# A change to a kernel

A Trainium2 kernel in Tile. Each change is traced through the code before it is run; then its result is given, and at the end why.

## The inputs

The reference program's inputs, by name, type and shape:

~~~text
x: float32 [6250, 128]
src: int32 [206250]
dst: int32 [206250]
edge_attr_128: float32 [206250, 128]
edge_attr_4: float32 [206250, 4]
edge_attr_8: float32 [206250, 8]
L0_gnn_W_l: float32 [128, 128]
L0_gnn_b_l: float32 [128]
L0_gnn_W_r: float32 [128, 128]
L0_gnn_b_r: float32 [128]
L0_gnn_W_e: float32 [128, 128]
L0_gnn_att: float32 [8, 16]
L0_gnn_b_att: float32 [128]
L0_gnn_W1: float32 [128, 512]
L0_gnn_b1: float32 [512]
L0_gnn_W2: float32 [512, 128]
L0_gnn_b2: float32 [128]
L0_gnn_g1: float32 [128]
L0_gnn_be1: float32 [128]
L0_gnn_g2: float32 [128]
L0_gnn_be2: float32 [128]
L1_gnn_W1_0e: float32 [32, 64]
L1_gnn_W1_1o: float32 [32, 64]
L1_gnn_W_mlp1: float32 [8, 64]
L1_gnn_W_mlp2: float32 [64, 64]
L1_gnn_Wp_00: float32 [64, 32]
L1_gnn_Wp_01: float32 [64, 32]
L1_gnn_Wp_10: float32 [64, 32]
L1_gnn_Wp_11: float32 [64, 32]
L1_gnn_W2_0e: float32 [64, 32]
L1_gnn_W2_1o: float32 [64, 32]
~~~

## The kernel

This version passes the check below. Parts that the changes do not touch are left out, as marked.

~~~python
import math
from contextlib import ExitStack
import concourse.bass as bass
import concourse.tile as tile
from concourse import mybir
from concourse._compat import with_exitstack
F32 = mybir.dt.float32
BF16 = mybir.dt.bfloat16
I32 = mybir.dt.int32
AF = mybir.ActivationFunctionType
OP = mybir.AluOpType
PSUM = bass.MemoryType.PSUM
DRAM = bass.MemoryType.DRAM
P = 128
D = 128
CH = 512
SUB = CH // P
LO = 64
# ... lines 19 to 26 left out
TU = 6
UE = TU * P
W = 32
H = 8
O = D // H
OW = O + 1
ZW = H * OW
G = 2
# ... lines 35 to 40 left out
def fast_sizes(n_nodes, n_edges):
    nt = -(-n_edges // P)
    nu = -(-nt // TU)
    up = -(-nu // P) * P
    return nu, up, -(-(n_nodes + 1) // P) * P
def fast_plan(n, e):
    nu, _, np_ = fast_sizes(n, e)
    nb = np_ // P
    cuts = [0, *range((nb - 1) % G or G, nb, G), nb]
    groups = [(b, c - b) for b, c in zip(cuts, cuts[1:])]
    done, need = [], [0] * nu
    for b, g in groups:
        q = min((b + g) * P / n, 1.0)
        u = min(nu - 1, int((q * e + SPREAD * math.sqrt(e * q * (1 - q))) / UE + 0.5))
        done.append(u)
# ... lines 56 to 58 left out
    left = nu - sum(head + tail)
    rest = (left % U,) if left % U else ()
    batches, u, end = [], 0, -2
    for m in head + rest + (U,) * (left // U) + tail:
        u += m
        end = max(u - 1, end + 2)
        batches.append((u - m, m, end))
    return groups, done, need, batches
END = object()
class Queue:
# ... lines 69 to 72 left out
    def step(self, u):
        n = len(self.groups)
        while self.next < min(n, self.first + self.lanes) and self.turns[self.next] <= u:
# ... lines 76 to 79 left out
        while self.first in self.ended:
            self.first += 1
    def rest(self):
        while self.first < len(self.groups):
            self.step(math.inf)
class Fast:
    def __init__(self, ctx, tc, n_nodes, n_edges, a, out):
# ... lines 87 to 90 left out
        self.NX = self.NP + W
        self.NT = self.NU * TU
# ... lines 93 to 99 left out
    def floats(self, pool, dx):
        df = pool.tile([P, UE + 2], F32, name="df")
        self.nc.scalar.activation(df, dx, AF.Copy)
        return df
    def prologue(self):
# ... lines 105 to 108 left out
        self.attb = keep.tile([P, TU // 2 * H, O], F32, name="fattb")
# ... lines 110 to 113 left out
        with tc.tile_pool(name="pro", bufs=1) as pro, tc.tile_pool(name="prow", bufs=3) as prow, \
                tc.tile_pool(name="prop", bufs=1, space=PSUM) as prop, tc.manual_schedule():
# ... lines 116 to 130 left out
            for j, df in enumerate([self.floats(prow, dx) for dx in dxs]):
# ... lines 132 to 137 left out
            nc.vector.tensor_scalar(bad[:, 2], bad[:, 2], float(W), None, op0=OP.is_ge)
# ... lines 139 to 147 left out
            for k in range(TU // 2):
                nc.vector.tensor_scalar(self.attb[:, k * H:(k + 1) * H], att.rearrange("p (h o) -> p h o", o=O),
                                        0.8, None, op0=OP.mult)
            nc.vector.tensor_scalar(att, att, 0.2, None, op0=OP.mult)
            for t, v in ((self.w3, pr), (self.b2, pb)):
                m = t.shape[1]
                hv = v.rearrange("p m (h o) -> p m h o", o=O)
                for i in range(m):
                    nc.vector.tensor_copy(t[:, i].rearrange("p (h o) -> p h o", o=OW)[:, :, :O], hv[:, i])
                nc.vector.tensor_mul(v, v, att[:, None, :].to_broadcast([P, m, D]))
                for i in range(m):
                    nc.vector.tensor_reduce(
                        t[:, i].rearrange("p (h o) -> p h o", o=OW)[:, :, O], hv[:, i],
                        axis=mybir.AxisListType.X, op=OP.add)
    def tables(self, acc, xlp):
        tc, nc, a, NU, UP, NP, NB, NX, NT = (
            self.tc, self.nc, self.a, self.NU, self.UP, self.NP, self.NB, self.NX, self.NT)
        J = UP // P
        keep, dram = self.fast, self.dram
        self.XL = dram.tile([NP, ZW], F32, name="fXL")
        self.XR = dram.tile([NX, 3, ZW], BF16, name="fXR")
        self.LB = dram.tile([UP, UE], BF16, name="fLB")
        self.NBG = dram.tile([UP, UE + 1], BF16, name="fNBG")
        self.HBG = dram.tile([UP, UE], BF16, name="fHBG")
        self.FEAT = dram.tile([NP, D], F32, name="fFEAT")
        self.BASE = dram.tile([NP, D], F32, name="fBASE")
        self.eps = keep.tile([P, 1], F32, name="feps")
        self.zero = keep.tile([P, 1, 1], F32, name="fzero")
        self.l = keep.tile([P, NU, TU], F32, name="fl")
        cst = keep.tile([P, a["consts"].shape[1]], F32, name="fcst")
        o = 0
        def c(w, rows=P):
            nonlocal o
# ... lines 181 to 187 stand in the diff
        with tc.tile_pool(name="tb1", bufs=1) as t1, tc.tile_pool(name="tb2", bufs=2) as t2, \
                tc.tile_pool(name="tbp", bufs=4, space=PSUM) as tp, \
                tc.tile_pool(name="trp", bufs=2, space=PSUM) as rp:
            xgs = []
            for u in range(min(RAW, NU)):
                xg = t1.tile([P, TU, D], F32, name="xg", bufs=RAW)
                for t in range(TU):
                    self.gather(xg[:, t, :], a["x"], u, t)
                xgs.append(xg)
            xts = []
            for i in range(0, NB, C):
                g = min(C, NB - i)
                xt = t1.tile([P, C * P], F32, name="xt", bufs=-(-NB // C))
                (nc.scalar if i else nc.sync).dma_start(xt[:, :g * P], a["xt"][:, i * P:(i + g) * P])
                xts += [xt[:, k * P:(k + 1) * P] for k in range(g)]
            nc.sync.dma_start(cst, a["consts"])
            rb = t1.tile([P, NU], I32, name="rb")
            nc.sync.dma_start(rb, raw(a["r0"], 0, [[0, P], [1, NU]]))
            nc.vector.memset(self.eps, 1e-5)
            nc.vector.memset(self.zero, 0.0)
            one = t1.tile([1, P], F32, name="one")
            nc.vector.memset(one, 1.0)
            def project(rows, which, bias=False):
                y = tp.tile([P, B, ZW], F32, name="y")
                g = len(rows)
                if bias:
                    nc.tensor.matmul(y[:, :g], one, self.b2[:1, which:which + 1].to_broadcast([1, g, ZW]),
                                     start=True, stop=False)
                for k, r in enumerate(rows):
                    nc.tensor.matmul(y[:, k], r, self.w3[:, which], start=not bias, stop=not bias or k == g - 1)
                return y[:, :g]
            def biased(to, y):
                nc.vector.tensor_add(to, y, self.b2[:, :1].to_broadcast([P, y.shape[1], ZW]))
# ... lines 221 to 237 left out
            nc.scalar.activation(acc, self.zero.to_broadcast([P, 2, NX]), AF.Copy)
# ... lines 239 to 248 left out
            for u, xg in enumerate(xgs):
                xgt = t1.tile([P, UE + 1], F32, name="cf")
                for t0 in range(0, TU, 3):
                    ps = rp.tile([P, 3 * P], F32, name="x")
                    for t in range(t0, t0 + 3):
                        nc.tensor.transpose(ps[:, (t - t0) * P:(t - t0 + 1) * P], xg[:, t], self.ident)
                    nc.scalar.activation(xgt[:, t0 * P:(t0 + 3) * P], ps, AF.Copy)
                xls[u] = xlp.tile([P, TU, ZW], F32, name="xl")
                for t in range(0, TU, B):
                    biased(xls[u][:, t:t + B], project([xgt[:, k * P:(k + 1) * P] for k in range(t, t + B)], 0))
            def parts(i):
# ... lines 260 to 263 left out
                nc.scalar.activation(pt[:, :, 0], y, AF.Copy)
                yield
                nc.vector.tensor_sub(tb, y, pt[:, :, 0])
                nc.scalar.activation(pt[:, :, 1], tb, AF.Copy)
# ... lines 268 to 271 left out
            def places(u):
                m = min(P, NU - u)
                dt = t1.tile([P, UE + 2], I32, name="dt")[:, :m * TU]
                nc.scalar.dma_start(dt, a["dstt"][:, u * TU:(u + m) * TU])
                for _ in range(WAIT):
                    yield
                nc.vector.tensor_tensor(self.l[:, u:u + m], dt.rearrange("p (u t) -> p u t", t=TU),
                                        rf[:, u:u + m, None].to_broadcast([P, m, TU]), op=OP.subtract)
            rf = t1.tile([P, NU], F32, name="rf")
            nc.vector.tensor_copy(rf, rb)
            zb = t1.tile([W, 3, ZW], BF16, name="zb")
            nc.vector.memset(zb, 0.0)
            nc.sync.dma_start(self.XR[NP:], zb)
            def orders():
                for j in range(1, J):
                    dx = self.edges(t1, j, nc.scalar)
                    for _ in range(WAIT):
                        yield
                    yield from order(j, dx)
            def all_places():
                for u in range(0, NU, P):
                    yield from places(u)
            rest = [orders(), all_places()]
            pieces = [parts(i) for i in range(0, NB, B)]
            n = len(pieces) + 2
            for k in range(n):
                for i in (k, k - 1, k - 2):
                    if 0 <= i < len(pieces):
                        next(pieces[i])
                for r in rest:
                    next(r, None)
            for r in rest:
                for _ in r:
                    pass
        return xls
    def gather(self, to, table, u, t):
        g = u * TU + t
        self.nc.gpsimd.indirect_dma_start(
            out=to, out_offset=None, in_=table,
            in_offset=bass.IndirectOffsetOnAxis(ap=self.src[:, g:g + 1], axis=0))
    def one_hot(self, pool, u):
        oh = pool.tile([P, TU, W], F32, name="oh")
        self.nc.vector.tensor_tensor(
            oh, self.l[:, u, :, None].to_broadcast([P, TU, W]),
            self.iota[:, None, :].to_broadcast([P, TU, W]), op=OP.is_equal)
        return oh
    def attention(self, acc, xlp, xls):
        tc, nc, a, NU = self.tc, self.nc, self.a, self.NU
        with ExitStack() as st:
            def pool(n, b, **k):
                return st.enter_context(tc.tile_pool(name=n, bufs=b, **k))
            ld, wk, b1, b2 = pool("ld", 3), pool("wk", 2), pool("b1", 1), pool("b2", 2)
            zp, mp, xp = pool("zp", 3, space=PSUM), pool("mp", 2, space=PSUM), pool("xp", 1, space=PSUM)
            last = b1.tile([H, 1], F32, name="last0")
            nc.vector.memset(last, -BIG)
            of = {u: (b, u - v) for b, (v, m, _) in enumerate(self.batches) for u in range(v, v + m)}
            ohs, eas, zs, prs, lgs, ms, sbs, nds = {}, {}, {}, {}, {}, {}, {}, {}
            ws = {"last": (H, last)}
            def load(u):
                if u >= RAW:
                    xls[u] = xlp.tile([P, TU, ZW], F32, name="xl")
                    for t in range(TU):
                        self.gather(xls[u][:, t, :], self.XL, u, t)
                ea = ld.tile([P, UE], F32, name="ea")
                nc.sync.dma_start(ea, a["eat"][u])
                lb = ld.tile([3 * W, UE], BF16, name="lb")
                nc.sync.dma_start(lb, raw(self.LB, u * UE, [[0, 3 * W], [1, UE]]))
                r = nc.sync.value_load(self.r0[0:1, u:u + 1], min_val=0, max_val=self.n)
                xr = ld.tile([3 * W, ZW], BF16, name="xr")
                for i in range(3):
                    nc.sync.dma_start(xr[i * W:(i + 1) * W], self.XR[bass.ds(r, W), i, :])
                eas[u] = ea, lb, xr
            def places(u):
                oht = ohs[u] = wk.tile([3 * W, UE], BF16, name="oht")
                nc.vector.tensor_scalar(oht, eas[u][1], self.i96[:3 * W], None, op0=OP.is_equal)
            def terms(u, half):
                ea, _, xr = eas[u]
                xl, oht = xls[u], ohs[u]
# ... lines 350 to 355 left out
                if half == 0:
                    nc.tensor.matmul(z, self.ident, xl[:, :3, :].rearrange("p t f -> p (t f)"),
# ... lines 358 to 360 left out
            def linear(u):
                prs[u] = wk.tile([P, TU * H, OW], F32, name="pr")
                for k in range(2):
# ... lines 364 to 366 left out
                    nc.scalar.activation(prs[u][:, 3 * H * k:3 * H * (k + 1), O],
                                         z.rearrange("p (h o) -> p h o", o=OW)[:, :, O], AF.Copy)
            def parts(u):
                for k in range(2):
                    z = zs.pop((u, k)).rearrange("p (h o) -> p h o", o=OW)
                    nc.vector.scalar_tensor_tensor(prs[u][:, 3 * H * k:3 * H * (k + 1), :O], z[:, :, :O], 0.0,
                                                   self.attb, op0=OP.max, op1=OP.mult)
            def logits(u):
                b, i = of[u]
                if i == 0:
                    lgs[b] = b2.tile([P, TU, R8], F32, name="lg")
                nc.vector.tensor_reduce(lgs[b][:, :, i * H:(i + 1) * H],
                                        prs.pop(u).rearrange("p (t h) o -> p t h o", h=H),
                                        axis=mybir.AxisListType.X, op=OP.add)
            def rows(b):
                v, m, _ = self.batches[b]
                R = m * H
                nb = b1.tile([R8, UE + 1], BF16, name="nb")
                nc.sync.dma_start(nb[:R], raw(self.NBG, v * (UE + 1), [[UE + 1, m], [0, H], [1, UE + 1]]))
                hb = b1.tile([R8, UE], BF16, name="hb")
                nc.sync.dma_start(hb[:R], raw(self.HBG, v * UE, [[UE, m], [0, H], [1, UE]]))
                lgt = b1.tile([R8, UE], F32, name="lgt")
                for t0 in range(0, TU, 4):
                    n = min(4, TU - t0)
                    ps = mp.tile([R8, 512], F32, name="m")
                    for k in range(n):
                        nc.tensor.transpose(ps[:R, k * P:(k + 1) * P], lgs[b][:, t0 + k, :R], self.ident)
                    nc.scalar.activation(lgt[:R, t0 * P:(t0 + n) * P], ps[:R, :n * P], AF.Copy)
                ws[b] = R, nb, hb, lgt
            def peaks(b):
                R, nb, hb, lgt = ws[b]
                up = b2.tile([R8, UE], F32, name="up")
                h = UE // 2
                nc.vector.tensor_tensor_scan(up[:R, :h], nb[:R, :h], lgt[:R, :h], -BIG, op0=OP.add, op1=OP.max)
                nc.vector.tensor_tensor_scan(up[:R, h:], nb[:R, h:UE], lgt[:R, h:], up[:R, h - 1:h],
                                             op0=OP.add, op1=OP.max)
                pk = b1.tile([R8, UE], F32, name="pk")
                nc.vector.tensor_tensor_scan(pk[:R, h:][:, ::-1], nb[:R, h + 1:][:, ::-1], up[:R, h:][:, ::-1], -BIG,
                                             op0=OP.add, op1=OP.max)
                nc.vector.tensor_tensor_scan(pk[:R, :h][:, ::-1], nb[:R, 1:h + 1][:, ::-1], up[:R, :h][:, ::-1],
                                             pk[:R, h:h + 1], op0=OP.add, op1=OP.max)
                c_ps = mp.tile([R8, 1], F32, name="m")
                L, last = ws["last"]
                nc.tensor.matmul(c_ps[:R], self.ident[:L, L - H:L - H + R], last, start=True, stop=False)
                nc.tensor.matmul(c_ps[:R], self.sh1[:R, :R], up[:R, UE - 1:], start=False, stop=True)
                cr = b1.tile([R8, 1], F32, name="cr")
                nc.scalar.activation(cr[:R], c_ps[:R], AF.Copy)
                ws["last"] = R, up[:R, UE - 1:]
                ws[b] = R, hb, pk, cr
            def shifts(b):
                R, hb, pk, cr = ws[b]
                gd = b1.tile([R8, UE], F32, name="gd")
                for s in (slice(0, UE // 2), slice(UE // 2, UE)):
                    nc.vector.scalar_tensor_tensor(gd[:R, s], hb[:R, s], cr[:R], pk[:R, s], op0=OP.add, op1=OP.max)
                sc = b2.tile([R8, 1], F32, name="sc")
                nc.vector.tensor_scalar(sc[:R], cr[:R], gd[:R, 0:1], 0.0, op0=OP.subtract, op1=OP.min)
                nc.scalar.activation(sc[:R], sc[:R], AF.Exp)
                sd = b2.tile([R8, U], F32, name="sd")
                nc.scalar.activation(sd[:R], self.bmask[:R], AF.Copy, scale=sc[:R])
                ws[b] = R, gd, sd
            def weights(b):
                R, gd, sd = ws[b]
                lg = lgs.pop(b)
                ex = xp.tile([P, TU, R], F32, name="ex")
                nc.tensor.matmul(ex, self.ident, lg[:, :, :R], start=True, stop=False)
                for t in range(TU):
                    nc.tensor.matmul(ex[:, t, :], gd[:R, t * P:(t + 1) * P], self.negi[:R, :R],
                                     start=False, stop=(t == TU - 1))
                nc.scalar.activation(ex, ex, AF.Exp)
                for i in range(R // H):
                    xv = xls[self.batches[b][0] + i].rearrange("p t (h o) -> p t h o", o=OW)
                    nc.scalar.activation(xv[:, :, :, O], ex[:, :, i * H:(i + 1) * H], AF.Copy)
                s_ps = mp.tile([P, U], F32, name="m")
                nc.tensor.matmul(s_ps, self.e128[:R], sd[:R], start=True, stop=True)
                s = b2.tile([P, U], F32, name="s", bufs=3)
                nc.scalar.activation(s, s_ps, AF.Copy)
                ws[b] = ex, s
            def messages(u):
                b, i = of[u]
                xl = xls.pop(u)
                xv = xl.rearrange("p t (h o) -> p t h o", o=OW)[:, :, :, :O]
                for t in range(0, TU, 3):
                    v = xv[:, t:t + 3]
# ... lines 450 to 474 stand in the diff
                nc.vector.scalar_tensor_tensor(v, v, ws[b][1][:, i:i + 1], nds.pop(u), op0=OP.mult, op1=OP.add)
            when, due, begun, k = {}, {}, {}, -1
            for b, (v, m, end) in enumerate(self.batches):
                late = b < len(self.batches) - len(TAIL)
                begun[end + late] = b
                w = end + late + 2
                due[max(k, w), k < w] = b
                k = max(k + 1, w + late)
                for u in range(v, v + m):
                    busy = late and {k - 1, k - 2} & set(begun)
                    if len(when.get(k, ())) == (2 if k > NU - ENDING and not busy else 1):
                        k += 1
                    when.setdefault(k, []).append(u)
            AHEAD = 2
            for u in range(min(AHEAD, NU)):
                load(u)
# ... lines 491 to 498 stand in the diff
                    load(k + AHEAD)
                if k == 2:
# ... lines 501 to 508 stand in the diff
                    shifts(begun[k - 2])
                if (k, True) in due:
# ... lines 511 to 518 stand in the diff
                if k + AHEAD < NU:
                    places(k + AHEAD)
                if k < NU:
                    logits(k)
                for u, c in zip(got, cs):
                    collect(u, c)
                for u in now:
                    ohs[u] = self.one_hot(wk, u)
                    messages(u)
                if (k, False) in due:
                    weights(due[k, False])
                if k in begun:
                    rows(begun[k])
                if k > 1:
                    nodes.step(max(got, default=-1))
            nodes.rest()
    def moments(self, pool, v, g):
        nc = self.nc
        st = pool.tile([P, G, 6], F32, name="st")
        mv = pool.tile([P, G, 2], F32, name="mv")
        rs = pool.tile([P, G], F32, name="rs")
        for k in range(g):
            nc.vector.bn_stats(st[:, k, :], v[:, k, :])
        for k in range(g):
            nc.vector.bn_aggr(mv[:, k, :], st[:, k, :])
        nc.scalar.activation(rs[:, :g], mv[:, :g, 1], AF.Sqrt, bias=self.eps)
        return mv, rs
    def norm(self, v, g, mv, rs):
        nc = self.nc
        nc.vector.reciprocal(rs[:, :g], rs[:, :g])
# ... lines 549 to 551 left out
    def nodes(self, st, acc):
        tc, nc, a = self.tc, self.nc, self.a
        ident = self.ident
        nw, n1 = st.enter_context(tc.tile_pool(name="nw", bufs=1)), st.enter_context(tc.tile_pool(name="n1", bufs=2))
# ... lines 556 to 568 left out
        xl = nw.tile([P, lg, D], F32, name="xlast")
        nc.scalar.dma_start(xl, a["x"][lb * P:(lb + lg) * P].rearrange("(b p) f -> p b f", p=P))
        def group(b, g, lane):
# ... lines 572 to 574 left out
            def each(v):
                return v[:, None, :].to_broadcast([P, g, D])
            def columns(v):
                t_ps = psum(G * P)
                for k in range(g):
                    nc.tensor.transpose(t_ps[:, k * P:(k + 1) * P], v[:, k, :], ident)
                t = n1.tile([P, G * P], F32, name="vt")
                nc.scalar.activation(t[:, :g * P], t_ps[:, :g * P], AF.Copy)
                return t
            last = b == lb
            if last:
                xs = xl
            else:
                xs = n1.tile([P, G, D], F32, name="xs")
                nc.sync.dma_start(xs[:, :g], a["x"][blocks].rearrange("(b p) f -> p b f", p=P))
            n_ps = psum(G, D + H)
            for k in range(g):
                s = slice((b + k) * P, (b + k + 1) * P)
                nc.tensor.matmul(n_ps[:, k, D:], acc[:, 1, s], self.sel, start=True, stop=True)
                nc.tensor.transpose(n_ps[:, k, :D], acc[:, 0, s], ident)
            yield
            iv = n1.tile([P, G, H], F32, name="iv")
            nc.vector.tensor_scalar(iv[:, :g], n_ps[:, :g, D:], 1e-16, None, op0=OP.add)
            nc.vector.reciprocal(iv[:, :g], iv[:, :g])
            h = n1.tile([P, G, D], F32, name="h")
            nc.vector.tensor_mul(
                h[:, :g].rearrange("p g (h o) -> p g h o", o=O),
                n_ps[:, :g, :D].rearrange("p g (h o) -> p g h o", o=O),
                iv[:, :g, :, None].to_broadcast([P, g, H, O]))
# ... lines 604 to 617 left out
            gt = n1.tile([P, FF // P, G * P], F32, name="gt")
            for j in range(0, FF // P, 2):
                f_ps = psum(2, G * P)
# ... lines 621 to 628 left out
            y_ps = psum(G, D)
# ... lines 630 to 651 left out
            ft = n1.tile([P, G, D], F32, name="ft")
            s_ps = psum(G, 2 * D)
            for k in range(g):
                nc.tensor.matmul(s_ps[:, k, :], xt[:, k * P:(k + 1) * P], wfs, start=True, stop=True)
            nc.scalar.activation(ft[:, :g], s_ps[:, :g, :D], AF.Copy, scale=1.0 / math.sqrt(32.0))
# ... lines 657 to 663 left out
        return [group(b, g, f"n{i % 2}") for i, (b, g) in enumerate(self.groups)]
    def convolution(self):
        tc, nc, a, NU = self.tc, self.nc, self.a, self.NU
        NPR, CT, FB = -(-NU // 2), 2, 8
        PARTS = TU // CT
        with ExitStack() as st:
            def pool(n, b, **k):
                return st.enter_context(tc.tile_pool(name=n, bufs=b, **k))
            cw, ld, wk = pool("fcw", 1), pool("fcl", 3), pool("fck", 2)
# ... lines 673 to 675 left out
            at, xs, a4s = own_ps[:, :W], own_ps[:, 128:384], own_ps[:, 384:384 + 8 * TU]
            nc.vector.tensor_copy(at, self.iota)
# ... lines 678 to 688 left out
            fs, e8s, e4s, hs, h1s, ws, ms, os, ys, nds = ({} for _ in range(10))
            NQ = PARTS * NPR
            def units(p):
                return min(2, NU - 2 * p)
            def rows(p, c):
                return slice(2 * CT * c, 2 * CT * (c + 1), 3 - units(p)), slice(0, 2 * CT, 3 - units(p))
            def load(p):
# ... lines 696 to 701 left out
                e4s[p] = ld.tile([P, 2 * TU, 4], F32, name="e4", bufs=4)
                nc.sync.dma_start(e4s[p], a["e4t"][:, p * 2 * TU:(p + 1) * 2 * TU, :])
            def fetch(p):
                f = fs[p] = ld.tile([P, 2 * TU, D], F32, name="f", bufs=FB)
                for t in range(TU):
                    for i in range(units(p)):
                        self.gather(f[:, 2 * t + i, :], self.FEAT, 2 * p + i, t)
            def radial(p, k, half):
                (x, m), sc = (e8s[p], 1.0 / math.sqrt(8.0)) if k == 0 else ((h1s[p], m2), 1.0 / 8.0)
                if half == 0:
                    (h1s, hs)[k][p] = wk.tile([P, UE], F32, name=f"h{k}")
# ... lines 713 to 721 left out
            def scale(p, c):
                v = ms[p, c] = wk.tile([P, 2 * CT, 2 * D], F32, name="v", bufs=3)
                for t in range(CT):
                    for i in range(units(p)):
                        e = 2 * (c * CT + t) + i
                        nc.scalar.activation(v[:, 2 * t + i, :D], fs[p][:, e, :], AF.Copy,
                                             scale=e4s[p][:, e, 3:4])
            def products(p, c):
                all_, own = rows(p, c)
                m = units(p)
                n = m * CT
                f, w, v = fs[p][:, all_], ws.pop((p, c))[:, own], ms[p, c][:, own]
                oh = os[p, c] = wk.tile([P, CT, 2, W], F32, name="oh")
                nc.vector.tensor_tensor(
                    oh[:, :, :m],
                    self.l[:, 2 * p:2 * p + m, c * CT:(c + 1) * CT].rearrange("p u t -> p t u")[:, :, :, None]
                    .to_broadcast([P, CT, m, W]),
                    at[:, None, None, :].to_broadcast([P, CT, m, W]), op=OP.is_equal)
# ... lines 740 to 742 left out
                def three(x):
                    return x[:, :, None, :].to_broadcast([P, n, 3, 32])
# ... lines 745 to 749 left out
                y = wk.tile([P, 2 * CT, 3, 32], F32, name="y")[:, own]
                nc.vector.tensor_mul(y, vector, a4[:, all_, :3, None].to_broadcast([P, n, 3, 32]))
                r = wk.tile([P, 2 * CT, 32], F32, name="r")[:, own]
# ... lines 753 to 755 left out
                nc.vector.tensor_mul(parts(v[:, :, D:D + 96]), three(x),
                                     e4s[p][:, all_, :3, None].to_broadcast([P, n, 3, 32]))
                nc.vector.tensor_mul(v[:, :, D + 96:], w[:, :, 96:], r)
            def sums(p, c):
                v, oh = ms.pop((p, c)), os.pop((p, c))
                if c == 0:
                    ys[p] = yp.tile([P, 512], F32, name="y_ps")
                for t in range(CT):
                    for i in range(units(p)):
                        q = 2 * i + t
                        nc.tensor.matmul(ys[p][q * W:(q + 1) * W, :2 * D], oh[:, t, i], v[:, 2 * t + i],
                                         start=(c == 0), stop=(c == PARTS - 1))
            def settle(p):
                R = units(p) * 2 * W
                y = wk.tile([P, 2 * D], F32, name="yc")
                nc.scalar.activation(y[:R], ys.pop(p)[:R, :2 * D], AF.Copy)
                ys[p] = y[:R]
            def sum_up(p):
                y, m = ys.pop(p), units(p)
                nd = nds[p] = np_.tile([P, G, D], F32, name="ps")
                for j in range(2):
                    nc.tensor.matmul(nd[:, j, :m * W], y[:, j * D:(j + 1) * D], self.s2[:m * 2 * W, :m * W],
                                     start=True, stop=True)
            def collect(p):
                nd = nds.pop(p)
                for i in range(units(p)):
                    u = 2 * p + i
                    r = nc.vector.value_load(self.r0[0:1, u:u + 1], min_val=0, max_val=self.n)
                    v = acc[:, :, bass.ds(r, W)]
                    nc.vector.tensor_add(v, v, nd[:, :, i * W:(i + 1) * W])
# ... lines 786 to 795 left out
            for q in range(NQ + PARTS):
# ... lines 797 to 801 left out
                if c == 1 and p:
                    sum_up(p - 1)
# ... lines 804 to 806 left out
                if 0 < q <= NQ:
                    sums((q - 1) // PARTS, (q - 1) % PARTS)
# ... lines 809 to 821 left out
    def finish(self, st, yp, acc):
# ... lines 823 to 827 left out
        def group(b, g):
            blocks = slice(b * P, (b + g) * P)
            v = f2.tile([P, G, D], F32, name="v")
            nc.sync.dma_start(v[:, :g], self.BASE[blocks].rearrange("(b p) f -> p b f", p=P))
            yield
            ps = yp.tile([P, G, D], F32, name="ps")
# ... lines 834 to 849 left out
    def run(self):
        tc, nc = self.tc, self.nc
        with tc.tile_pool(name="frun", bufs=1) as self.fast, tc.manual_schedule():
            with tc.tile_pool(name="xla", bufs=1) as xla, tc.tile_pool(name="xlp", bufs=19) as xlp:
# ... lines 854 to 863 left out
):
    nc = tc.nc
    EP = src.shape[0] * src.shape[1]
    T = EP // P
    NCK = EP // CH
    NP = x.shape[0]
    NB = NP // P
    NH = NP // LO
    G = max(g for g in range(1, 14) if T % g == 0)
    NG = T // G
    const = ctx.enter_context(tc.tile_pool(name="const", bufs=1))
# ... lines 875 to 882 left out
    END = dram.tile([NH, LO], I32, name="END")
    HAS = dram.tile([NH, LO], F32, name="HAS")
# ... lines 885 to 888 left out
    nc.gpsimd.iota(jp, pattern=[[1, P]], base=0, channel_multiplier=-1)
    ident = const.tile([P, P], F32, name="ident")
    nc.vector.tensor_scalar(ident, jp, 0.0, None, op0=OP.is_equal)
# ... lines 892 to 895 left out
    with tc.tile_pool(name="tab", bufs=1) as tab, tc.tile_pool(name="tabw", bufs=3) as tabw, \
            tc.tile_pool(name="tabp", bufs=2, space=PSUM) as tabp:
# ... lines 898 to 902 left out
        for b, g in group_sizes(2):
            xt_ps = tabp.tile([P, 2, P], F32, name="xt_ps")
            for k in range(g):
                nc.tensor.transpose(xt_ps[:, k, :], x_sb[:, b + k, :], ident)
            xt = tabw.tile([P, 2, P], F32, name="xt")
            nc.scalar.activation(xt[:, :g], xt_ps[:, :g], AF.Copy)
# ... lines 909 to 911 left out
            for s in range(2):
                nc.vector.tensor_add(
                    xlr[:, s, b:b + g, :], y_ps[:, :g, s * D:(s + 1) * D],
                    blr[:, None, s * D:(s + 1) * D].to_broadcast([P, g, D]))
        nc.sync.dma_start(XL.rearrange("(p b) f -> p b f", b=NB), xlr[:, 0])
        nc.sync.dma_start(XR.rearrange("(p b) f -> p b f", b=NB), xlr[:, 1])
    with tc.tile_pool(name="srt", bufs=1) as srt, tc.tile_pool(name="srtw", bufs=2) as srtw:
        jf = srt.tile([P, P], F32, name="jf")
        nc.gpsimd.iota(jf, pattern=[[1, P]], base=0, channel_multiplier=0,
                       allow_small_or_imprecise_dtypes=True)
        identb = srt.tile([P, P], BF16, name="identb")
        nc.vector.tensor_copy(identb, ident)
        before = srt.tile([P, P], F32, name="before")
        nc.vector.tensor_scalar(before, jp, 0.0, None, op0=OP.is_lt)
        after = srt.tile([P, P], F32, name="after")
        nc.vector.tensor_scalar(after, jp, 0.0, None, op0=OP.is_gt)
        rec = srt.tile([P, T, 4], I32, name="rec")
        dst_i = srt.tile([P, T], I32, name="dst_i")
        src_i = srt.tile([P, T], I32, name="src_i")
        nc.sync.dma_start(dst_i, dst)
        nc.scalar.dma_start(src_i, src)
        eid = srt.tile([P, T], I32, name="eid")
        nc.gpsimd.iota(eid, pattern=[[1, T]], base=0, channel_multiplier=T)
        nc.vector.tensor_scalar(rec[:, :, 0], eid, float(n_edges - 1), None, op0=OP.min)
        nc.vector.tensor_copy(rec[:, :, 1], src_i)
        nc.vector.tensor_copy(rec[:, :, 2], dst_i)
        nc.vector.memset(rec[:, :, 3], 0)
        lo_i = srt.tile([P, T], I32, name="lo_i")
        nc.vector.tensor_scalar(lo_i, dst_i, LO - 1, None, op0=OP.bitwise_and)
        dst_f = srt.tile([P, T], F32, name="dst_f")
        nc.vector.tensor_copy(dst_f, dst_i)
        lo_f = srt.tile([P, T], F32, name="lo_f")
        nc.vector.tensor_copy(lo_f, lo_i)
        hi_f = srt.tile([P, T], F32, name="hi_f")
        nc.vector.tensor_sub(hi_f, dst_f, lo_f)
        nc.vector.tensor_scalar(hi_f, hi_f, 1.0 / LO, None, op0=OP.mult)
        def one_hots(t):
            oh = srtw.tile([P, G, NH], BF16, name="oh")
            nc.vector.tensor_tensor(
                oh, hi_f[:, t:t + G, None].to_broadcast([P, G, NH]),
                jf[:, None, :NH].to_broadcast([P, G, NH]), op=OP.is_equal)
            ol = srtw.tile([P, G, LO], BF16, name="ol")
            nc.vector.tensor_tensor(
                ol, lo_f[:, t:t + G, None].to_broadcast([P, G, LO]),
                jf[:, None, :LO].to_broadcast([P, G, LO]), op=OP.is_equal)
            return oh, ol
        with tc.tile_pool(name="cntp", bufs=1, space=PSUM) as cntp:
            cnt_ps = cntp.tile([NH, LO], F32, name="cnt_ps")
            for g in range(NG):
                oh, ol = one_hots(g * G)
                for k in range(G):
                    t = g * G + k
                    nc.tensor.matmul(cnt_ps, oh[:, k, :], ol[:, k, :],
                                     start=(t == 0), stop=(t == T - 1))
            cnt = srt.tile([NH, LO], F32, name="cnt")
            nc.vector.tensor_copy(cnt, cnt_ps)
            zeros = srt.tile([NH, LO], F32, name="zeros")
            nc.vector.memset(zeros, 0.0)
            upto = srt.tile([NH, LO], F32, name="upto")
            nc.vector.tensor_tensor_scan(upto, cnt, zeros, 0.0, op0=OP.add, op1=OP.add)
            off_ps = cntp.tile([NH, 1], F32, name="off_ps")
            nc.tensor.matmul(off_ps, after[:NH, :NH], upto[:, LO - 1:LO], start=True, stop=True)
            off = srt.tile([NH, 1], F32, name="off")
            nc.vector.tensor_copy(off, off_ps)
        start = srtw.tile([NH, LO], F32, name="start", bufs=3)
        nc.vector.scalar_tensor_tensor(start, upto, off, cnt, op0=OP.add, op1=OP.subtract)
        end_f = srt.tile([NH, LO], F32, name="end_f")
        nc.vector.tensor_scalar(end_f, upto, off, -1.0, op0=OP.add, op1=OP.add)
        end_i = srt.tile([NH, LO], I32, name="end_i")
        nc.vector.tensor_scalar(end_i, end_f, 0.0, None, op0=OP.max)
        has_f = srt.tile([NH, LO], F32, name="has_f")
# ... lines 983 to 985 left out
        with tc.tile_pool(name="rnkp", bufs=2, space=PSUM) as rnkp:
            for g in range(NG):
                oh, ol = one_hots(g * G)
                at = srtw.tile([P, 2, G], F32, name="at")
                for k in range(G):
                    t = g * G + k
                    oht_ps = rnkp.tile([NH, P], BF16, name="oht_ps")
                    nc.tensor.transpose(oht_ps, oh[:, k, :], identb)
                    oht = srtw.tile([NH, P], F32, name="oht")
                    nc.scalar.activation(oht, oht_ps, AF.Copy)
                    look = rnkp.tile([P, LO], F32, name="look")
                    nc.tensor.matmul(look, oht, start, start=True, stop=True)
                    same = rnkp.tile([P, P], F32, name="same")
                    nc.tensor.transpose(same, dst_f[:, t:t + 1].to_broadcast([P, P]), ident)
                    more = rnkp.tile([NH, LO], F32, name="more")
                    nc.tensor.matmul(more, oh[:, k, :], ol[:, k, :], start=True, stop=True)
                    junk = srtw.tile([P, P], F32, name="junk")
                    nc.vector.scalar_tensor_tensor(
                        junk, same, dst_f[:, t:t + 1], before, op0=OP.is_equal, op1=OP.mult,
                        accum_out=at[:, 0, k:k + 1])
                    junk2 = srtw.tile([P, LO], F32, name="junk2")
# ... lines 1007 to 1009 left out
                    if t < T - 1:
                        moved = srtw.tile([NH, LO], F32, name="start", bufs=3)
                        nc.vector.tensor_add(moved, start, more)
                        start = moved
                pos = srtw.tile([P, G], I32, name="pos")
                nc.vector.tensor_add(pos, at[:, 0, :], at[:, 1, :])
                p_of = srtw.tile([P, G], I32, name="p_of")
                nc.vector.tensor_scalar(p_of, pos, P - 1, None, op0=OP.bitwise_and)
                t_of = srtw.tile([P, G], I32, name="t_of")
                nc.vector.tensor_scalar(t_of, pos, 7, None, op0=OP.logical_shift_right)
                row = srtw.tile([P, G], I32, name="row")
                nc.vector.scalar_tensor_tensor(row, p_of, float(T), t_of, op0=OP.mult, op1=OP.add)
                for k in range(G):
                    st = nc.gpsimd.indirect_dma_start(
                        out=REC, out_offset=bass.IndirectOffsetOnAxis(ap=row[:, k:k + 1], axis=0),
                        in_=rec[:, g * G + k, :], in_offset=None)
# ... lines 1026 to 1034 left out
    with tc.tile_pool(name="flg", bufs=1) as flg, tc.tile_pool(name="flgw", bufs=3) as flgw, \
            tc.tile_pool(name="flgp", bufs=2, space=PSUM) as flgp:
# ... lines 1037 to 1039 left out
        for t in range(0, T, P):
            w = min(P, T - t)
            here_ps = flgp.tile([P, P], F32, name="here_ps")
            nc.tensor.transpose(here_ps[:w], dst_s[:, t + 1:t + 1 + w], ident)
            prev_ps = flgp.tile([P, P], F32, name="prev_ps")
            nc.tensor.transpose(prev_ps[:w], dst_s[:, t:t + w], ident)
# ... lines 1046 to 1060 left out
    def store_rows(o_ps, o_sb, scaled, table, c, scale):
        for s in range(SUB):
            nc.tensor.transpose(o_ps[:, s, :], scaled[:, s * P:(s + 1) * P], ident)
        nc.scalar.activation(o_sb, o_ps, AF.Copy, scale=scale)
        nc.sync.dma_start(
            table[c * CH:(c + 1) * CH, :].rearrange("(s p) f -> p s f", p=P), o_sb)
    with tc.tile_pool(name="gw", bufs=1) as gw, tc.tile_pool(name="g3", bufs=3) as g3, \
            tc.tile_pool(name="g2", bufs=2) as g2, tc.tile_pool(name="gp", bufs=1, space=PSUM) as gp:
# ... lines 1069 to 1075 left out
        for c in range(NCK):
            ea = g3.tile([P, SUB, EW], F32, name="ea")
            xl = g3.tile([P, SUB, D], F32, name="xl")
            xr = g3.tile([P, SUB, D], F32, name="xr")
            for s in range(SUB):
                gather(ea[:, s, :], edges, idx[:, c * SUB + s, 0:1])
                gather(xl[:, s, :], XL, idx[:, c * SUB + s, 1:2])
# ... lines 1083 to 1088 left out
            for s in range(SUB):
                nc.tensor.transpose(eat_ps[:, s * P:(s + 1) * P], ea[:, s, :D], ident)
                nc.tensor.transpose(e16_ps[:, s * P:(s + 1) * P], ea[:, s, D:], ident)
                nc.tensor.transpose(xlt[:, s * P:(s + 1) * P], xl[:, s, :], ident)
            eat = g2.tile([P, CH], F32, name="eat")
            nc.scalar.activation(eat, eat_ps, AF.Copy)
            e16 = g2.tile([EX, CH], F32, name="e16")
            nc.scalar.activation(e16, e16_ps, AF.Copy)
# ... lines 1097 to 1099 left out
            for s in range(SUB):
                nc.tensor.matmul(m_ps[:, s * P:(s + 1) * P], xl[:, s, :], ident, start=False, stop=False)
                nc.tensor.matmul(m_ps[:, s * P:(s + 1) * P], xr[:, s, :], ident, start=False,
                                 stop=(s == SUB - 1))
            mm = g2.tile([P, CH], F32, name="mm")
            nc.scalar.activation(mm, m_ps, AF.Copy)
# ... lines 1106 to 1129 left out
            at = g2.tile([P, CH], F32, name="at")
# ... lines 1131 to 1150 left out
    with tc.tile_pool(name="nw", bufs=1) as nw, tc.tile_pool(name="n2", bufs=2) as n2, \
            tc.tile_pool(name="np", bufs=2, space=PSUM) as npp:
# ... lines 1153 to 1164 left out
        def each(v, g):
            return v[:, None, :].to_broadcast([P, g, D])
        def columns(v, g, name):
            t_ps = npp.tile([P, 4 * P], F32, name="t_ps")
            for k in range(g):
                nc.tensor.transpose(t_ps[:, k * P:(k + 1) * P], v[:, k, :], ident)
            t = n2.tile([P, 4 * P], F32, name=name)
            nc.scalar.activation(t[:, :g * P], t_ps[:, :g * P], AF.Copy)
            return t
        for b, g in group_sizes(4):
# ... lines 1175 to 1211 left out
            for k in range(0, g, 2):
# ... lines 1213 to 1218 left out
                nc.scalar.activation(feat[:, a:a + n, :], s_ps[:, :n, :D], AF.Copy,
                                     scale=1.0 / math.sqrt(32.0))
                nc.scalar.activation(own[:, a:a + n, :], s_ps[:, :n, D:], AF.Copy,
                                     scale=math.cos(math.pi / 8.0) / math.sqrt(32.0))
        nc.sync.dma_start(FEAT.rearrange("(p b) f -> p b f", b=NB), feat)
    with tc.tile_pool(name="cw", bufs=1) as cw, tc.tile_pool(name="c3", bufs=3) as c3, \
            tc.tile_pool(name="c2", bufs=2) as c2, tc.tile_pool(name="cp", bufs=1, space=PSUM) as cp:
# ... lines 1226 to 1243 left out
        for c in range(NCK):
# ... lines 1245 to 1249 left out
            av = c3.tile([P, CH], F32, name="av")
            nc.sync.dma_start(av, raw(E16, c * EX * CH, [[0, P // 4], [CH, 4], [1, CH]]))
# ... lines 1252 to 1268 left out
            for s in range(SUB):
                nc.tensor.transpose(ft[:, s * P:(s + 1) * P], fr[:, s, :], ident)
            fa = c2.tile([P, CH], F32, name="fa")
            nc.vector.tensor_mul(fa, ft, av)
# ... lines 1273 to 1278 left out
            nc.vector.tensor_mul(gb, sc_ps, av)
# ... lines 1280 to 1289 left out
    with tc.tile_pool(name="f2", bufs=2) as f2:
# ... lines 1291 to 1297 left out
            for k in range(g):
                nc.vector.scalar_tensor_tensor(v[:, k, :], agg[:, k, :], has_sb[:, b + k:b + k + 1],
                                               v[:, k, :], op0=OP.mult, op1=OP.add)
            y = f2.tile([P, 4, D], F32, name="y")
            norm(f2, y, v, g)
            nc.sync.dma_start(o[:, b:b + g, :], y[:, :g, :])
def _fast_layout(a, g, q):
    import numpy as np
    f = np.float32
    n, e = a["x"].shape[0], a["src"].shape[0]
    NU, UP, NP = fast_sizes(n, e)
    EP = NU * UE
    def padded(v, size, fill):
        return np.concatenate([v, np.full((size - len(v),) + v.shape[1:], fill, v.dtype)])
    dst = padded(a["dst"], EP, n)
    more = np.repeat(np.arange(n + 1, n + 1 + UP - NU), UE).astype(dst.dtype)
    dstf = np.concatenate([np.full(1, -1, dst.dtype), dst, more, np.full(1, 2 * n + UP, dst.dtype)])
    x = padded(a["x"], NP, 0)
    ea = padded(a["edge_attr_128"], EP, 0).reshape(NU, UE, D).transpose(0, 2, 1)
    pairs = -(-NU // 2)
    e8 = padded(a["edge_attr_8"], pairs * 2 * UE, 0).reshape(pairs, 2, UE, 8)
    e8 = e8.transpose(0, 1, 3, 2).reshape(pairs, 16, UE)
    e4 = padded(a["edge_attr_4"], pairs * 2 * UE, 0).reshape(pairs, 2, TU, P, 4).transpose(3, 0, 2, 1, 4)
    e4 = e4.reshape(P, -1, 4)[:, :, [1, 2, 3, 0]]
    p = np.arange(P)
    k = np.arange(R8)
    def same(r, c):
        m = np.zeros((P, len(c)), f)
        m[:len(r)] = r[:, None] == c[None]
        return m
# ... lines 1328 to 1334 stand in the diff
        same(p, np.arange(H) * O),
        (p % W)[:, None].astype(f),
        same(p // (2 * W) * W + p % W, np.arange(2 * W))], axis=1)
    u = np.arange(32)
    outer = [u] + [32 + u * 3 + i for i in range(3)]
    inner = [c * 32 + u for c in range(4)]
    wfs = np.zeros((D, 2 * D), f)
    w2ab = np.zeros((D, 2, D), f)
    for c in range(4):
        w1 = q["W1_0e"] if c == 0 else q["W1_1o"]
        wfs[np.ix_(outer[c], inner[c])] = w1[:, :32]
        wfs[np.ix_(outer[c], D + outer[c])] = w1[:, 32:]
        w2 = q["W2_0e"] if c == 0 else q["W2_1o"]
        first, second = (w2[:32], w2[32:]) if c == 0 else (w2[32:], w2[:32])
        w2ab[inner[c][:, None], 0, outer[c][None]] = first
        w2ab[inner[(c + 3) % 4][:, None], 1, outer[c][None]] = second
    m1 = np.zeros((P, EB, P), f)
    m2 = np.zeros((P, P), f)
    for i in range(2):
        for k in range(EB):
            m1[k * 16 + i * 8:k * 16 + i * 8 + 8, k, i * 64:i * 64 + 64] = q["W_mlp1"]
        m2[i * 64:i * 64 + 64, i * 64:i * 64 + 64] = q["W_mlp2"]
    wq = np.zeros((P, 2 * D), f)
    for i in range(2):
        wq[i * 64:i * 64 + 64, i * D:(i + 1) * D] = np.concatenate(
            [q["Wp_00"], q["Wp_01"], q["Wp_10"], q["Wp_11"]], axis=1)
    arrays = {
        "consts": consts,
        "r0": dst[::UE][None],
        "need": np.array(fast_plan(n, e)[2], np.int32)[None],
# ... lines 1365 to 1386 left out
def _layout(inputs):
# ... lines 1388 to 1391 left out
    slots = -(-e // CH) * CH
# ... lines 1393 to 1407 left out
    u = np.arange(32)
# ... lines 1409 to 1475 left out
~~~

## The check

Each version is built for the chip and then run in the instruction-level simulator with its race detector on. The run must end, and the outputs must be finite and agree with the reference within bounds. A version can fail by a data race, a semaphore race, a deadlock, NaN or inf, wrong values, a read of memory that it has not written, or a refusal by the build. The simulator fills memory that was never written with NaN and refuses most reads of bytes that still belong to an earlier tile. Tile gives a tile its slot at its first write; tiles of one tag take their slots in the order in which the code first writes them, while other ready work may be reordered; a deadlock over slots is found when the kernel is built.

## Change 1, to the kernel above

~~~diff
--- before.py
+++ after.py
@@ -181,7 +181,7 @@
             v = cst[:rows, o:o + w]
             o += w
             return v
-        self.ident, self.iota, self.s4 = c(P), c(W), c(W)
+        self.ident, self.iota = c(P), c(W)
         self.e128, self.sh1, self.negi = c(P, R8), c(R8, R8), c(R8, R8)
         self.bmask, self.sel, self.i96, self.s2 = c(U, R8), c(H), c(1), c(2 * W)
         C, B, WAIT, PT = 7, 3, 3, 4
@@ -450,25 +450,29 @@
                     nc.vector.tensor_mul(
                         v, v, ws[b][0][:, t:t + 3, i * H:(i + 1) * H, None].to_broadcast([P, 3, H, O]))
                 ms[u] = xl, ohs.pop(u)
-            def sums(u):
-                xl, oh = ms.pop(u)
+            def sums(units):
+                R = len(units) * 2 * W
                 ag = mp.tile([P, ZW], F32, name="m")
-                for t in range(TU):
-                    q = t % 4
-                    nc.tensor.matmul(ag[q * W:(q + 1) * W], oh[:, t, :], xl[:, t, :],
-                                     start=(t < 4), stop=(t + 4 >= TU))
-                sb = sbs[u] = wk.tile([P, 2, D], F32, name="sb")
-                av = ag.rearrange("p (h o) -> p h o", o=OW)
-                nc.scalar.activation(sb[:, 0].rearrange("p (h o) -> p h o", o=O), av[:, :, :O], AF.Copy)
-                nc.scalar.activation(sb[:, 1].rearrange("p (h o) -> p h o", o=O),
-                                     av[:, :, O:].to_broadcast([P, H, O]), AF.Copy)
+                for i, u in enumerate(units):
+                    xl, oh = ms.pop(u)
+                    for t in range(TU):
+                        q = 2 * i + t % 2
+                        nc.tensor.matmul(ag[q * W:(q + 1) * W], oh[:, t, :], xl[:, t, :],
+                                         start=(t < 2), stop=(t + 2 >= TU))
+                sb = sbs[units] = wk.tile([P, 2, D], F32, name="sb")
+                av = ag[:R].rearrange("p (h o) -> p h o", o=OW)
+                nc.scalar.activation(sb[:R, 0].rearrange("p (h o) -> p h o", o=O), av[:, :, :O], AF.Copy)
+                nc.scalar.activation(sb[:R, 1].rearrange("p (h o) -> p h o", o=O),
+                                     av[:, :, O:].to_broadcast([R, H, O]), AF.Copy)
             def sum_up(units):
-                nd = mp.tile([P, 2, 2, W], F32, name="m")
+                m = len(units)
+                nd = mp.tile([P, 2, 2 * W], F32, name="m")
+                sb = sbs.pop(units)
+                for j in range(2):
+                    nc.tensor.matmul(nd[:, j, :m * W], sb[:m * 2 * W, j], self.s2[:m * 2 * W, :m * W],
+                                     start=True, stop=True)
                 for i, u in enumerate(units):
-                    sb = sbs.pop(u)
-                    for j in range(2):
-                        nc.tensor.matmul(nd[:, i, j], sb[:, j], self.s4, start=True, stop=True)
-                    nds[u] = nd[:, i]
+                    nds[u] = nd[:, :, i * W:(i + 1) * W]
             def collect(u, c):
                 b, i = of[u]
                 v = acc[:, :, bass.ds(c, W)]
@@ -491,8 +495,16 @@
                 places(u)
             for half in range(2):
                 terms(0, half)
+            left, pairs = [], {}
+            for k in range(max(when) + 1):
+                left += when.get(k, [])
+                while len(left) > (k < max(when)):
+                    pairs.setdefault(k, []).append(tuple(left[:2]))
+                    left = left[2:]
             for k in range(max(when) + 4):
-                now, sums_of, ups_of, got = (when.get(k - i, []) for i in range(4))
+                now = when.get(k, [])
+                sums_of, ups_of, got = (pairs.get(k - i, []) for i in range(1, 4))
+                got = [u for units in got for u in units]
                 if k < NU:
                     linear(k)
                 if k + AHEAD < NU:
@@ -501,8 +513,8 @@
                     nodes = Queue(self.nodes(st, acc), self.done, 2)
                 if k + 1 < NU:
                     terms(k + 1, 0)
-                if ups_of:
-                    sum_up(ups_of)
+                for units in ups_of:
+                    sum_up(units)
                 if k + 1 < NU:
                     terms(k + 1, 1)
                 if k - 2 in begun:
@@ -511,8 +523,8 @@
                     weights(due[k, True])
                 if k - 1 in begun:
                     peaks(begun[k - 1])
-                for u in sums_of:
-                    sums(u)
+                for units in sums_of:
+                    sums(units)
                 cs = [nc.vector.value_load(self.r0[0:1, u:u + 1], min_val=0, max_val=self.n) for u in got]
                 if k < NU:
                     parts(k)
@@ -1328,7 +1340,6 @@
     consts = np.concatenate([
         same(p, p),
         np.tile(np.arange(W, dtype=f), (P, 1)),
-        same(p % W, np.arange(W)),
         same(k % H, p // O),
         same(k + H, k),
         -same(k, k), same(k // H, np.arange(U)),
~~~

### Trace

1. The hunks, in order.
- Hunk 1: `self.s4` is dropped; every later `c(...)` column offset into `cst` moves down by W = 32.
- Hunk 2: `sums` takes a tuple of units and fills one PSUM tile `ag` (tag `m`, pool `mp`, 2 bufs) with quadrant `q = 2 * i + t % 2`; `sb` (tag `sb`, pool `wk`, 2 bufs) is per pair. `sum_up` uses `nd` as [P, 2, 64] and `self.s2`.
- Hunk 3: builds `pairs`; `sums_of`, `ups_of`, `got` come from `pairs`, `now` still from `when`. This alters the lifetimes of tags `xl` (19 bufs), `oh` (`wk`, 2 bufs), `m`, `sb`.
- Hunks 4 and 5: loops over the pairs.
- Hunk 6: the host drops `same(p % W, np.arange(W))` from `consts`.

2. Do the constants still line up? Device order: ident, iota, e128, sh1, negi, bmask, sel, i96, s2. Host order after the removal: `same(p, p)`, the tiled arange, `same(k % H, p // O)`, `same(k + H, k)`, `-same(k, k)`, `same(k // H, ...)`, sel, `p % W`, s2. Both lose the third entry, 32 columns wide, and `cst` takes its width from `a["consts"].shape[1]`. The only printed use of `self.s4` goes with the old `sum_up`; left-out lines cannot be searched.

3. Accumulation in `ag`. ZW = 136 fp32 = 544 bytes, inside one 2 KiB bank. Unit 0: t = 0, 2, 4 go to partitions 0-31 and t = 1, 3, 5 to 32-63. Unit 1 uses 64-95 and 96-127. `start=(t < 2)` falls on the first write of each quadrant, `stop=(t + 2 >= TU)` on t = 4, 5, the last of each. The Trainium skill, "PSUM — Partial Sum Buffer", states that a start clears the written-bits only on the quadrants it writes, so the four groups leave each other alone. For a single unit R = 64, and `ag[:R]` reads only quadrants 0 and 1, which were written.

4. `sum_up`. `nd` is 128 fp32 per partition. `s2[p, c]` is 1 where `p // 64 * 32 + p % 32 == c`. Rows 0-63 fold onto columns 0-31 (unit 0) and rows 64-127 onto columns 32-63 (unit 1). The stationary operand `sb[:m*64, j]` is [64m, 128], the moving one [64m, 32m], the output [128, 32m]; both inputs start at partition 0. The start of j = 1 clears bits, not data, and each matmul is a whole group. `nds[u]` is [P, 2, W], matching `acc[:, :, bass.ds(c, W)]`. With m = 1 only written rows and columns are read. The arithmetic holds.

5. The pairing loop. For k < max(when) the test is `len(left) > 1`, so one leftover unit is carried. At k = max(when) the test is `> 0` and everything drains. The main loop runs to max(when) + 3, so `got = pairs[k - 3]` reaches the last pair. With one unit per trip from k0: pairs[k0+1] = (0, 1), pairs[k0+3] = (2, 3). A batch ending only shifts the trips.

6. Tag `oh`, one unit per trip: does a third tile need a slot before a release?
- Trip k0: `one_hot` writes oh(0).
- Trip k0+1: oh(1); both slots are held.
- Trip k0+2: `sums((0, 1))` stands before `for u in now`, so both readers precede the write of oh(2).
- Trip k0+4: `sums((2, 3))` precedes oh(4).
At most two tiles are live, which 2 bufs hold.

7. Tag `oh`, two units in one trip. `len(when.get(k, ())) == (2 if k > NU - ENDING and not busy else 1)` lets late trips carry two units. Case even: nothing carried, `when[k] = [a, b]`, pair (a, b), two live, as before the change. Case odd: c is carried from trip k-1 and `when[k] = [a, b]`.
- oh(c) is written at trip k-1. It is not in `pairs[k-1]`, so the `sums` of trip k do not read it.
- Trip k writes oh(a) into the second slot, then `messages(a)`, then oh(b) needs a slot while oh(c) and oh(a) are both unread.
- pairs[k] = (c, a), b is carried; `sums((c, a))` is written in trip k+1.
Three tiles of a 2-slot tag are live. The old code never exceeded two, since the `sums` of trip k+1 consumed all of `when[k]`. If k = max(when), pairs[k] = [(c, a), (b,)] and the same three are live.

8. Is the odd case a cycle or a stall? oh(b) waits for the matmuls of `sums((c, a))`. Their data, oh(c), oh(a) and the `messages` results, precede oh(b) on VectorE. `run` opens `tc.manual_schedule()`; how strictly it fixes queue order is not printed. The other waits matter:
- `ag` needs a slot of tag `m`, whose tiles are first written in code order. Ahead of it come `rows` and `weights` tiles of trip k and `nd` of trip k+1.
- `nd` of trip k+1 exists if pairs[k-1] does; it is released by `collect` in trip k+2 and holds one slot, leaving the other for `ag`.
- On TensorE, `terms(k + 1, ...)`, `peaks` and node work stand ahead of `sums` in trip k+1. `peaks` has `nc.tensor.matmul(c_ps[:R], self.sh1[:R, :R], up[:R, UE - 1:], ...)`, reading `up` from VectorE scans written after oh(b), and `c_ps` takes tag `m` before `ag`.
- The Trainium skill, "TensorE: Matmul & The Clock Gate", states that matmuls run in program order and VectorE's queue is strict FIFO.
In written order, oh(b) waits on `sums`, `sums` sits behind any TensorE work that waits on later VectorE work, and that work sits behind oh(b). The cycle closes on a trip where such work is present; otherwise the result is a stall only.

9. Does the odd case occur? ENDING, U, TAIL and the head sizes are left out, so the parity cannot be computed. The parity at a double trip is the count of all earlier units. It flips at every single-unit trip. Any double trip entered at odd parity gives three live tiles.

10. Tag `m` and `sb`. Two pairs in one trip arise only at k = max(when) with three units left; `sb` then needs 2 slots and has 2. The two `nd` tiles fill both `m` slots until `collect`, and no later `ag` is left to wait. Otherwise one `nd` and one `ag` are live at most.

11. Tag `xl`. A carried unit holds its tile one trip longer, or across a gap between batches, out of 19 slots. The peak depends on RAW and the batch sizes, which are left out. A carried unit's `collect` also reads `ws[b][1]` later; `s` has 3 bufs, and the delay is far below three batches. `nodes.step(max(got, default=-1))` follows the new `got`, and units are still collected in ascending order.

12. Weighing. Values, shapes and constants check out, and Tile orders tracked accesses, so races and wrong values are unlikely. The one fault found is slot pressure on `oh` (and, less clearly, `xl`), which would show as a deadlock at build. It is conditional on the parity of the hidden schedule constants. The tail offers several double trips mixed with forced single trips and with `peaks` work, so meeting it is somewhat more likely than not. The forecast is a deadlock, with a pass as the close alternative.

Verdict before the run: it deadlocks (chance of passing: 42 in 100).

### Result

The version deadlocked.

~~~text
DeadlockException: Deadlock detected!
Tile xl_24822 (needed by I-24825, InstDMACopy from kernel.py::309) is waiting for a slot of tag 'xl' (without tag= or offset=, a tile's tag is its name) of pool 'xlp' (bufs=19); all of that tag's slots are held by xl_22904, xl_22994, xl_23129, xl_23206, xl_23317, xl_23391, xl_23501, xl_23570, xl_23701, xl_23790, xl_23930, xl_24009, xl_24115, xl_24192, xl_24303, xl_24381, xl_24511, xl_24603, xl_24723.
Tile oh_24366 (needed by I-24367, InstTensorTensor from kernel.py::314) is waiting for a slot of tag 'oh' (without tag= or offset=, a tile's tag is its name) of pool 'wk' (bufs=2); all of that tag's slots are held by oh_24284, oh_24362.
Tile z_24425 (needed by I-24426, InstMatmult from kernel.py::354) is waiting for a slot of tag 'z' (without tag= or offset=, a tile's tag is its name) of pool 'zp' (bufs=3); all of that tag's slots are held by z_24339, z_24350, z_24417.
If the tiles on a line above must be live at the same time, raise bufs= for their tag or give some of them another tag.
  line 1483, in kernel: with tile.TileContext(nc) as tc:
~~~

## Trying a fix

Step 7 found it: oh_24366 is its oh(b), with oh_24284 (carried) and oh_24362 filling the 2 slots of `wk`. z_24425 closes step 8's cycle; xl_24822 waits downstream. The pairing must flush the carried unit before a double trip; this needs no extra memory.

~~~diff
--- before.py
+++ after.py
@@ -499,5 +499,5 @@
             for k in range(max(when) + 1):
                 left += when.get(k, [])
-                while len(left) > (k < max(when)):
+                while len(left) > (k < max(when) and len(when.get(k + 1, ())) < 2):
                     pairs.setdefault(k, []).append(tuple(left[:2]))
                     left = left[2:]
~~~

No unit is carried into a double trip, so its two `oh` tiles find both slots free: `sums` of the flushed unit is written before `for u in now`. Single trips still pair up. Each trip then forms at most one tuple, so `m` and `sb` pressure does not grow. A lone unit uses R = 64, already covered. The remaining risk is an `xl` or `m` wait in the tail, behind left-out constants, that the first deadlock hid. A pass is likely. Chance of passing: 84 in 100.

The patched version passed the check.

The run confirms that keeping a carried unit out of a two-unit trip ends the deadlock, with `bufs` unchanged; the patch, which was not run on a chip, cures the fault for the check. It does not show which cycle closed: step 8 developed one through `peaks`, and the `z` link is likely only. Given up is part of the pairing: a flushed unit gets its own `sums` and `sum_up`. No other printed place needs it.

## Why change 1 failed

The rule, from the code and the message: a tile beyond its tag's `bufs` waits for a release, and the build deadlocks when that release is itself ordered behind the waiting tile. The releasing matmuls likely sit on TensorE behind the `terms` calls of their own trip, which wait for a slot that `parts` frees by a VectorE read written after oh(b). Before the change, `sums` consumed all of `when[k - 1]` ahead of the next `one_hot`.

On a chip. The build stops while the instructions are being ordered, so no program exists and nothing reaches a chip.

The trace in hindsight. Step 7 decided it: three live `oh` tiles against 2 bufs. Step 10's last sentence is false: when two consecutive trips each form a pair, `sum_up` writes the new `nd` before `collect` of the same trip reads the previous one, so two `nd` tiles are live there, and if the next trip forms a pair too, its `ag` needs a slot while both are held; step 8's "leaving the other for `ag`" misses the same tile. This did not decide the result. Step 8 named `terms(k + 1, ...)` among the work ahead of `sums`, but developed the cycle through `peaks` and tag `m`; the message shows no `m` wait and points, likely, to `z` and `parts`. The deadlock makes it likely that step 9's odd case occurs, and the pass of the patched version, which removes that case and nothing else, bears it out. On step 11, 19 `xl` slots suffice in the patched version, although units can still be carried from single trips and across gaps. Steps 8, 9 and 11 rested on what is not printed (ENDING, U, TAIL, RAW, how strictly `tc.manual_schedule()` fixes queue order).

To carry over. When a change regroups consumers so that an item is carried into a later trip, recount the live tiles of every tag that item holds, at the trip that produces the most new tiles, against that tag's bufs. Where the count is too high, check whether the release can come without the waiting tile: if it can, there is only a wait.
